# A change to a kernel

A Trainium2 kernel in Tile for eight cores. Each change is traced through the code before it is run; then its result is given, and at the end why.

## The inputs

From the reference program:

~~~python
kernel_name = 'mk_conv_seq_d1_conv_nchw384_r4_a9dfc2'
~~~

The reference program's inputs, by name, type and shape, before any split over the cores:

~~~text
x: bfloat16 [32, 96, 56, 56]
L0_conv_g1: bfloat16 [96]
L0_conv_b1: bfloat16 [96]
L0_conv_w_qkv: bfloat16 [96, 288]
L0_conv_b_qkv: bfloat16 [288]
L0_conv_w_proj: bfloat16 [96, 96]
L0_conv_b_proj: bfloat16 [96]
L0_conv_g2: bfloat16 [96]
L0_conv_b2: bfloat16 [96]
L0_conv_w_fc1: bfloat16 [96, 192]
L0_conv_b_fc1: bfloat16 [192]
L0_conv_w_fc2: bfloat16 [192, 96]
L0_conv_b_fc2: bfloat16 [96]
~~~

## The kernel

This version passes the check below.

~~~python
import numpy as np
import concourse.bass as bass
import concourse.tile as tile
from concourse import mybir
from concourse.libnrt import (
    PhysicalAddress,
    get_dma_mask_from_physical,
    logical_to_physical_core_id,
)
BF = mybir.dt.bfloat16
F32 = mybir.dt.float32
I32 = mybir.dt.int32
ACT = mybir.ActivationFunctionType
ALU = mybir.AluOpType
N_IMG = 4
C = 96
T = 3136
HP = 1792
BT = 392
PRE = "L0_conv_"
def input_shard_spec():
    return {"x": (("core_a", "core_b", "hbm"), None, None, None)}
def _constants():
    eye = np.eye(128, dtype=np.float32)
    center = np.eye(96, dtype=np.float32) - 1.0 / 96.0
    onehot = np.zeros((96, 7), np.float32)
    onehot[:, 3] = 1.0
    hmask = np.zeros((96, 4), np.float32)
    for p in range(96):
        hmask[p, (p // 8) % 4] = 1.0
    mj = np.zeros((96, 3, 64), np.float32)
    mi = np.zeros((96, 3, 4, 49), np.float32)
    reg = np.zeros((3, 49), np.int64)
    for r in range(7):
        for c in range(7):
            reg[0, r * 7 + c] = int(c >= 4)
            reg[1, r * 7 + c] = int(r >= 4)
            reg[2, r * 7 + c] = 2 * int(r >= 4) + int(c >= 4)
    for g in range(3):
        for t in range(3):
            for k in range(4):
                ind = (reg[t] == k).astype(np.float32)
                if not ind.any():
                    continue
                mj[32 * g + k, t, :49] = -100.0 * (1.0 - ind)
                mi[32 * g + k, t, :, :] = ind[None, :]
    return eye, center, onehot, hmask, mj.reshape(96, -1), mi.reshape(96, -1)
def kernel(tc, ins, outs):
    nc = tc.nc
    x_in = ins["x"]
    out = outs[0]
    P = lambda k: ins[PRE + k]
    stage = nc.dram_tensor("stage_in", [7, N_IMG, 2, C, T // 2], BF)
    from contextlib import ExitStack
    with ExitStack() as es:
        es.enter_context(nc.allow_low_precision(reason="bf16 activations"))
        const = es.enter_context(tc.tile_pool(name="const", bufs=1))
        sb = es.enter_context(tc.tile_pool(name="sb", bufs=2))
        dr = es.enter_context(tc.tile_pool(name="dr", bufs=2, space=bass.MemoryType.DRAM))
        psS = es.enter_context(tc.tile_pool(name="psS", bufs=2, space=bass.MemoryType.PSUM))
        psM = es.enter_context(tc.tile_pool(name="psM", bufs=4, space=bass.MemoryType.PSUM))
        def mm_psum(parts=128, cols=512, dt=F32):
            return psM.tile([parts, cols], dt, name="mm", tag="mm")
        xn = []
        for n in range(N_IMG):
            t = sb.tile([C, 56, 56], BF, name="xn")
            nc.sync.dma_start(out=t[:, 0:53, :], in_=x_in[n, :, 3:56, :])
            nc.sync.dma_start(out=t[:, 53:56, :], in_=x_in[n, :, 0:3, :])
            xn.append(t)
        eye, center, onehot, hmask, mj, mi = _constants()
        def const_load(name, arr, dt):
            src = nc.inline_tensor(arr, name=name + "_src")
            t = const.tile(list(arr.shape), dt, name=name)
            nc.gpsimd.dma_start(t[:], src[:])
            return t
        identb = const_load("identb", eye, BF)
        centf = const_load("centf", center, F32)
        oneh = const_load("oneh", onehot, BF)
        hm = const_load("hm", hmask, F32)
        mjt = const_load("mjt", mj, BF)
        mit = const_load("mit", mi, BF)
        def col_load(key, lo, hi):
            t16 = const.tile([hi - lo, 1], BF, name=f"{key}{lo}_h")
            nc.scalar.dma_start(out=t16[:], in_=P(key)[lo:hi].rearrange("(c o) -> c o", o=1))
            t = const.tile([hi - lo, 1], F32, name=f"{key}{lo}_f")
            nc.vector.tensor_copy(out=t[:], in_=t16[:])
            return t16, t
        wqkv_b = const.tile([C, 288], BF, name="wqkv_b")
        nc.scalar.dma_start(out=wqkv_b[:], in_=P("w_qkv")[:, :])
        wp = const.tile([C, C], BF, name="wp")
        nc.scalar.dma_start(out=wp[:], in_=P("w_proj")[:, :])
        w1_b = const.tile([C, 192], BF, name="w1_b")
        nc.scalar.dma_start(out=w1_b[:], in_=P("w_fc1")[:, :])
        w2a = const.tile([128, C], BF, name="w2a")
        nc.scalar.dma_start(out=w2a[:], in_=P("w_fc2")[0:128, :])
        w2b = const.tile([128, 2, C], BF, name="w2b")
        nc.vector.memset(w2b[:], 0.0)
        nc.scalar.dma_start(out=w2b[0:64, 0, :], in_=P("w_fc2")[128:192, :])
        nc.scalar.dma_start(out=w2b[64:128, 1, :], in_=P("w_fc2")[128:192, :])
        g1h, g1 = col_load("g1", 0, 96)
        b1h, b1 = col_load("b1", 0, 96)
        g2h, g2 = col_load("g2", 0, 96)
        b2h, b2 = col_load("b2", 0, 96)
        _, bq = col_load("b_qkv", 0, 96)
        _, bk = col_load("b_qkv", 96, 192)
        _, bv = col_load("b_qkv", 192, 288)
        _, bp = col_load("b_proj", 0, 96)
        _, bf1a = col_load("b_fc1", 0, 128)
        bf1b16 = const.tile([128, 1], BF, name="bf1b16")
        for h in range(2):
            nc.scalar.dma_start(out=bf1b16[64 * h:64 * h + 64, :],
                                in_=P("b_fc1")[128:192].rearrange("(c o) -> c o", o=1))
        _, bf2 = col_load("b_fc2", 0, 96)
        epsc = const.tile([128, 1], F32, name="epsc")
        nc.vector.memset(epsc[:], 1e-5)
        wgf = const.tile([C, 288], F32, name="wgf")
        nc.vector.tensor_scalar(out=wgf[:], in0=wqkv_b[:], scalar1=g1[:], scalar2=None, op0=ALU.mult)
        ps = mm_psum()
        nc.tensor.matmul(ps[0:96, 0:288], lhsT=centf[:], rhs=wgf[:], start=True, stop=True)
        wq = const.tile([C, 96], BF, name="wq")
        nc.vector.tensor_scalar(out=wq[:], in0=ps[0:96, 0:96], scalar1=8 ** -0.5, scalar2=None, op0=ALU.mult)
        wkv = const.tile([C, 192], BF, name="wkv")
        nc.vector.tensor_copy(out=wkv[:], in_=ps[0:96, 96:288])
        w1f = const.tile([C, 192], F32, name="w1f")
        nc.vector.tensor_scalar(out=w1f[:], in0=w1_b[:], scalar1=g2[:], scalar2=None, op0=ALU.mult)
        ps = mm_psum()
        nc.tensor.matmul(ps[0:96, 0:192], lhsT=centf[:], rhs=w1f[:], start=True, stop=True)
        w1 = const.tile([C, 192], BF, name="w1")
        nc.vector.tensor_copy(out=w1[:], in_=ps[0:96, 0:192])
        ps = mm_psum()
        for i in range(3):
            nc.tensor.matmul(ps[0:96, 2 * i:2 * i + 1], lhsT=wqkv_b[:, 96 * i:96 * i + 96], rhs=b1h[:],
                             start=True, stop=True)
        nc.tensor.matmul(ps[0:128, 8:9], lhsT=w1_b[:, 0:128], rhs=b2h[:], start=True, stop=True)
        nc.tensor.matmul(ps[0:64, 10:11], lhsT=w1_b[:, 128:192], rhs=b2h[:], start=True, stop=True)
        nc.tensor.matmul(ps[64:128, 10:11], lhsT=w1_b[:, 128:192], rhs=b2h[:], start=True, stop=True)
        qb = const.tile([C, 1], F32, name="qb")
        nc.vector.tensor_scalar(out=qb[:], in0=ps[0:96, 0:1], scalar1=bq[:], scalar2=8 ** -0.5,
                                op0=ALU.add, op1=ALU.mult)
        kb = const.tile([C, 1], F32, name="kb")
        nc.vector.tensor_scalar(out=kb[:], in0=ps[0:96, 2:3], scalar1=bk[:], scalar2=None, op0=ALU.add)
        vb = const.tile([C, 1], F32, name="vb")
        nc.vector.tensor_scalar(out=vb[:], in0=ps[0:96, 4:5], scalar1=bv[:], scalar2=None, op0=ALU.add)
        fb1a = const.tile([128, 1], F32, name="fb1a")
        nc.vector.tensor_scalar(out=fb1a[:], in0=ps[:, 8:9], scalar1=bf1a[:], scalar2=None, op0=ALU.add)
        fb1b = const.tile([128, 1], F32, name="fb1b")
        nc.vector.tensor_tensor(out=fb1b[:], in0=ps[:, 10:11], in1=bf1b16[:], op=ALU.add)
        wpf = const.tile([C, C], F32, name="wpf")
        nc.vector.tensor_copy(out=wpf[:], in_=wp[:])
        ps = mm_psum()
        nc.tensor.matmul(ps[0:96, 0:1], lhsT=wpf[:], rhs=vb[:], start=True, stop=True)
        pb = const.tile([C, 1], F32, name="pb")
        nc.vector.tensor_scalar(out=pb[:], in0=ps[0:96, 0:1], scalar1=bp[:], scalar2=None, op0=ALU.add)
        NB = 3
        kpads, vbds, pts = [], [], []
        for i in range(NB):
            t = const.tile([C, 8, 64], BF, name=f"kpad{i}")
            nc.gpsimd.memset(t[:], 0.0)
            kpads.append(t)
            t = const.tile([128, 4, 2, 12, 9], BF, name=f"vbd{i}")
            nc.gpsimd.memset(t[:], 0.0)
            nc.gpsimd.memset(t[0:49, :, 0, :, 8:9], 1.0)
            nc.gpsimd.memset(t[64:113, :, 1, :, 8:9], 1.0)
            vbds.append(t)
        NPT = 6
        for i in range(NPT):
            t = const.tile([128, 4 * 196 + 16], BF, name=f"pt{i}")
            nc.gpsimd.memset(t[:, 784:800], 1.0)
            pts.append(t)
        xss = []
        for i in range(2):
            t = const.tile([C, T + 16], BF, name=f"xs{i}")
            nc.gpsimd.memset(t[:, T:T + 16], 0.0)
            xss.append(t)
        def padded(name, num):
            ts = []
            for i in range(num):
                t = const.tile([C, 2, HP], BF, name=f"{name}{i}")
                nc.gpsimd.memset(t[:, :, 1568:HP], 0.0)
                ts.append(t)
            return ts
        xwp = padded("xw", 3)
        fp = padded("f", 2)
        xs2s = [const.tile([C, T], BF, name=f"xs2_{i}") for i in range(2)]
        qbds = []
        for i in range(2):
            t = const.tile([C, 4, T], BF, name=f"qbd{i}")
            (nc.vector if i == 0 else nc.gpsimd).memset(t[:], 0.0)
            qbds.append(t)
        ones = const.tile([C, 1], BF, name="ones")
        nc.vector.memset(ones[:], 1.0)
        def layernorm(src, dst, halves):
            nh = len(halves)
            nc_ = 14 * nh
            h0 = halves[0]
            x2 = sb.tile([C, nh, HP], BF, name=f"x2{nh}", bufs=3 - nh)
            for k in range(nh):
                nc.vector.tensor_tensor(out=x2[:, k], in0=src[:, h0 + k], in1=src[:, h0 + k], op=ALU.mult)
                yield
            st = mm_psum()
            for part, sv in enumerate((src[:, h0:h0 + nh], x2[:])):
                for k in range(nh):
                    v = sv[:, k].rearrange("p (a c) -> p c a", c=14)
                    for c in range(14):
                        col = part * nc_ + k * 14 + c
                        nc.tensor.matmul(st[:, col:col + 1], lhsT=v[:, c, :], rhs=ones[:], start=True, stop=True)
            ms = sb.tile([128, 56], F32, name="ms")
            nc.vector.tensor_scalar(out=ms[:, 0:2 * nc_], in0=st[:, 0:2 * nc_], scalar1=1.0 / 96, scalar2=None,
                                    op0=ALU.mult)
            yield
            var = sb.tile([128, 28], F32, name="var")[:, 0:nc_]
            sq = sb.tile([128, 28], F32, name="sq")[:, 0:nc_]
            y = sb.tile([128, 28], F32, name="y")[:, 0:nc_]
            r = sb.tile([128, 28], BF, name="rr")[:, 0:nc_]
            nc.vector.tensor_tensor(out=sq, in0=ms[:, 0:nc_], in1=ms[:, 0:nc_], op=ALU.mult)
            nc.vector.tensor_tensor(out=var, in0=ms[:, nc_:2 * nc_], in1=sq, op=ALU.subtract)
            nc.vector.tensor_scalar(out=var, in0=var, scalar1=0.0, scalar2=1e-5, op0=ALU.max, op1=ALU.add)
            nc.vector.tensor_scalar(out=y.bitcast(I32), in0=var.bitcast(I32), scalar1=1, scalar2=None,
                                    op0=ALU.logical_shift_right)
            nc.vector.tensor_scalar(out=y.bitcast(I32), in0=y.bitcast(I32), scalar1=-1.0,
                                    scalar2=float(0x5F3759DF), op0=ALU.mult, op1=ALU.add)
            for it in range(3):
                nc.vector.tensor_tensor(out=sq, in0=y, in1=y, op=ALU.mult)
                nc.vector.scalar_tensor_tensor(out=sq, in0=sq, scalar=-0.5, in1=var, op0=ALU.mult, op1=ALU.mult)
                nc.vector.scalar_tensor_tensor(out=r if it == 2 else y, in0=sq, scalar=1.5, in1=y,
                                               op0=ALU.add, op1=ALU.mult)
            rd = dr.tile([nh, 112, 14], BF, name=f"rd{nh}")
            nc.sync.dma_start(out=rd[:].rearrange("h p c -> p h c"),
                              in_=r[0:112].rearrange("p (h c) -> p h c", h=nh))
            rb = sb.tile([C, nh, 1568], BF, name=f"rb{nh}", bufs=3 - nh)
            nc.sync.dma_start(out=rb[:], in_=rd[:].rearrange("h p c -> (h p c)").partition_broadcast(C))
            yield
            yield
            for k in range(nh):
                q = slice((h0 + k) * 1568, (h0 + k) * 1568 + 1568)
                nc.vector.tensor_tensor(out=dst[:, q], in0=src[:, h0 + k, 0:1568], in1=rb[:, k], op=ALU.mult)
                yield
        def permute(n):
            xw = xwp[n % 3]
            ds = [xw[:, h, 0:1568].rearrange("p (wr wc r c) -> p wr wc r c", wr=4, wc=8, r=7) for h in range(2)]
            s = xn[n][:].rearrange("p (wr r) c -> p wr r c", r=7)
            for wr in range(8):
                o_ = ds[wr // 4][:, wr % 4, 0:7].rearrange("p w r c -> p r w c")
                i_ = s[:, wr, :, 3:52].rearrange("p r (w c) -> p r w c", c=7)
                if n == 0 and wr % 2:
                    nc.vector.tensor_copy(out=o_, in_=i_)
                else:
                    nc.gpsimd.tensor_copy(out=o_, in_=i_)
                if wr % 2:
                    yield
            for h in range(2):
                nc.gpsimd.tensor_copy(out=ds[h][:, :, 7, :, 0:4], in_=s[:, 4 * h:4 * h + 4, :, 52:56])
                nc.gpsimd.tensor_copy(out=ds[h][:, :, 7, :, 4:7], in_=s[:, 4 * h:4 * h + 4, :, 0:3])
            yield
        cnt = {"b": 0, "pt": 0}
        def qproj(n, xs):
            qt = sb.tile([C, T], BF, name="qt", bufs=1)
            for b in range(8):
                ps = mm_psum()
                nc.tensor.matmul(ps[0:96, 0:BT], lhsT=wq[:], rhs=xs[:, b * BT:b * BT + BT], start=True, stop=True)
                nc.scalar.activation(out=qt[:, b * BT:(b + 1) * BT], in_=ps[0:96, 0:BT], func=ACT.Identity,
                                     bias=qb[:])
                if b % 4 == 3:
                    hs = slice((b - 3) * BT, (b + 1) * BT)
                    for r in range(4):
                        for g in range(3):
                            rows = slice(32 * g + 8 * r, 32 * g + 8 * r + 8)
                            nc.sync.dma_start(out=qbds[n % 2][rows, r, hs], in_=qt[rows, hs])
                yield
        WINS = [[(dp * 4 + y), (dp * 4 + 2 + y)] for dp in range(2) for y in range(2)]
        kps, vs, ops, ons, ots, ptg = {}, {}, {}, {}, {}, {}
        def kv(i):
            n, wr = divmod(i, 8)
            xs, t0 = xss[n % 2], wr * BT
            kp, vbd = kpads[i % NB], vbds[i % NB]
            ps = mm_psum()
            nc.tensor.matmul(ps[0:96, 0:BT], lhsT=wkv[:, 0:96], rhs=xs[:, t0:t0 + BT], start=True, stop=True)
            nc.vector.tensor_copy(out=kp[:, :, 0:49], in_=ps[0:96, 0:BT].rearrange("p (w j) -> p w j", j=49))
            ps = mm_psum()
            for pr in range(4):
                for w in range(2):
                    win = WINS[pr][w]
                    nc.tensor.matmul(ps[64 * w:64 * w + 64, 96 * pr:96 * pr + 96],
                                     lhsT=xs[:, t0 + win * 49:t0 + win * 49 + 64], rhs=wkv[:, 96:192],
                                     start=True, stop=True)
            for w in range(2):
                s = slice(64 * w, 64 * w + 49)
                (nc.vector.tensor_copy if w else nc.scalar.copy)(
                    out=vbd[s, :, w, :, 0:8], in_=ps[s, 0:384].rearrange("p (a h d) -> p a h d", a=4, h=12))
        def scores(i, g):
            n, wr = divmod(i, 8)
            qbd, t0, kp = qbds[n % 2], wr * BT, kpads[i % NB]
            S = psS.tile([128, 2, 512], F32, name="S")
            gs = slice(32 * g, 32 * g + 32)
            for pr in range(4):
                for w in range(2):
                    win = WINS[pr][w]
                    o = S[64 * w:64 * w + 64, pr // 2, (pr % 2) * 196:(pr % 2) * 196 + 196]
                    mt = (1 if wr == 7 else -1) if win < 7 else (2 if wr == 7 else 0)
                    nc.tensor.matmul(o, lhsT=kp[gs, win, :], rhs=qbd[gs, :, t0 + win * 49:t0 + win * 49 + 49],
                                     start=True, stop=(mt < 0))
                    if mt >= 0:
                        nc.tensor.matmul(o, lhsT=mjt[gs, mt * 64:mt * 64 + 64],
                                         rhs=mit[gs, mt * 196:mt * 196 + 196], start=False, stop=True)
            pt = pts[(3 * i + g) % NPT]
            nc.scalar.activation(out=pt[:, 0:784].rearrange("p (a c) -> p a c", a=2), in_=S[:, :, 0:392],
                                 func=ACT.Exp)
            ptg[i, g] = pt
        def pv(i, g):
            if g == 0:
                ops[i] = mm_psum()
            ov = ops[i][:, 0:432].rearrange("p (a w h e) -> p a w h e", a=2, w=2, h=12)
            for dp in range(2):
                for h in range(4 * g, 4 * g + 4):
                    for y in range(2):
                        pr = dp * 2 + y
                        c0 = pr * 196 + (h % 4) * 49
                        nc.tensor.matmul(ov[64 * y:64 * y + 64, dp, :, h, :], lhsT=ptg[i, g][:, c0:c0 + 64],
                                         rhs=vbds[i % NB][:, pr, :, h, :], start=True, stop=True)
        def norm(i):
            o2 = ops.pop(i)[:, 0:432].rearrange("p (b e) -> p b e", e=9)
            rs = sb.tile([128, 48], F32, name="rs", bufs=3)
            nc.vector.reciprocal(out=rs[:].rearrange("p (b o) -> p b o", o=1), in_=o2[:, :, 8:9])
            on = sb.tile([128, 4, 96], BF, name="on", bufs=3)
            nc.vector.tensor_tensor(out=on[:].rearrange("p a (h d) -> p (a h) d", d=8), in0=o2[:, :, 0:8],
                                    in1=rs[:].rearrange("p (b o) -> p b o", o=1).to_broadcast([128, 48, 8]),
                                    op=ALU.mult)
            ons[i] = on
        def transp(i):
            pt_ = mm_psum(128, 512, BF)
            on = ons.pop(i)
            for a in range(4):
                nc.tensor.transpose(pt_[0:96, 128 * a:128 * a + 128], on[:, a, :], identb[:])
            ot = sb.tile([C, BT], BF, name="ot", bufs=3)
            nc.scalar.copy(out=ot[:].rearrange("p (w i) -> p w i", i=49),
                           in_=pt_[0:96, :].rearrange("p (w i) -> p w i", i=64)[:, :, 0:49])
            ots[i] = ot
        def proj(i):
            n, wr = divmod(i, 8)
            hs = (wr // 4, slice(wr % 4 * BT, wr % 4 * BT + BT))
            ps = mm_psum()
            nc.tensor.matmul(ps[0:96, 0:BT], lhsT=wp[:], rhs=ots.pop(i)[:], start=True, stop=True)
            nc.vector.scalar_tensor_tensor(out=fp[n % 2][:, hs[0], hs[1]], in0=ps[0:96, 0:BT], scalar=pb[:],
                                           in1=xwp[n % 3][:, hs[0], hs[1]], op0=ALU.add, op1=ALU.add)
        def ln2(n, half):
            yield from layernorm(fp[n % 2], xs2s[n % 2], [half])
        def mlp(n, half):
            f, xs2 = fp[n % 2], xs2s[n % 2]
            ow = sb.tile([C, 28, 56], BF, name="ow")
            h1s, h2s = {}, {}
            def up(bp2):
                t0 = half * 1568 + bp2 * 784
                hb = mm_psum()
                for k in range(2):
                    ha = mm_psum()
                    nc.tensor.matmul(ha[:, 0:BT], lhsT=w1[:, 0:128], rhs=xs2[:, t0 + k * BT:t0 + k * BT + BT],
                                     start=True, stop=True)
                    nc.tensor.matmul(hb[64 * k:64 * k + 64, 0:BT], lhsT=w1[:, 128:192],
                                     rhs=xs2[:, t0 + k * BT:t0 + k * BT + BT], start=True, stop=True)
                    h1 = sb.tile([128, BT], BF, name="h1", bufs=4)
                    nc.scalar.activation(out=h1[:], in_=ha[:, 0:BT], func=ACT.Gelu, bias=fb1a[:])
                    h1s[bp2, k] = h1
                h2 = sb.tile([128, BT], BF, name="h2", bufs=2)
                nc.scalar.activation(out=h2[:], in_=hb[:, 0:BT], func=ACT.Gelu, bias=fb1b[:])
                h2s[bp2] = h2
            def down(bp2):
                for k in range(2):
                    tt = bp2 * 784 + k * BT
                    ps = mm_psum()
                    nc.tensor.matmul(ps[0:96, 0:BT], lhsT=w2a[:], rhs=h1s[bp2, k][:], start=True, stop=False)
                    nc.tensor.matmul(ps[0:96, 0:BT], lhsT=w2b[:, k, :], rhs=h2s[bp2][:], start=False, stop=True)
                    o = sb.tile([C, BT], BF, name="o", bufs=3)
                    nc.vector.scalar_tensor_tensor(out=o[:], in0=ps[0:96, 0:BT], scalar=bf2[:],
                                                   in1=f[:, half, tt:tt + BT], op0=ALU.add, op1=ALU.add)
                    lr = (bp2 * 2 + k) * 7
                    d = ow[:, lr:lr + 7, :]
                    sv = o[:].rearrange("p (w r c) -> p r w c", w=8, r=7)
                    nc.gpsimd.tensor_copy(out=d[:, :, 3:52].rearrange("p r (w c) -> p r w c", c=7),
                                          in_=sv[:, :, 0:7, :])
                    nc.gpsimd.tensor_copy(out=d[:, :, 52:56], in_=sv[:, :, 7, 0:4])
                    nc.gpsimd.tensor_copy(out=d[:, :, 0:3], in_=sv[:, :, 7, 4:7])
            up(0)
            yield
            up(1)
            yield
            down(0)
            yield
            down(1)
            emit_out(n, half, ow)
        groups = [list(range(8))]
        tcc = es.enter_context(tc.collective(replica_groups=groups, shared_outs=[stage[:]], sems=2 * N_IMG))
        def rows_out(imgs, half):
            if half == 0:
                return [((0, 28), (3, 31))]
            return [((0, 25), (31, 56)), ((25, 28), (0, 3))]
        def emit_out(n, half, ow):
            ch = n * 2 + half
            if ow is not None:
                for (a0, a1), (i0, i1) in rows_out(n, half):
                    nc.sync.dma_start(out=out[n, :, i0:i1, :], in_=ow[:, a0:a1, :])
            for arm in tc.SwitchCoreId([mybir.EngineType.Pool, mybir.EngineType.SP], n=256):
                rank = arm.logical % 8
                base = arm.logical - rank
                phys = [logical_to_physical_core_id(base + r, arm.node_id_4) for r in range(8)]
                pa = PhysicalAddress.from_phys(phys[0], node_id=arm.node_id_4)
                if rank:
                    if ow is not None:
                        tcc.remote_dma(stage[rank - 1, n, half], ow[:].rearrange("p a b -> p (a b)"),
                                       remote_sem=tcc.sems[ch], pid=pa.pnc, routing_id=pa.rid,
                                       dma_engine_mask=get_dma_mask_from_physical(phys[rank], phys[0]))
                elif ch > 0:
                    if ch == 1:
                        tcc.wait_entry_barrier(synchronizes=[stage[:]])
                    pn, ph = divmod(ch - 1, 2)
                    inc = sum(bin(get_dma_mask_from_physical(phys[r], phys[0])).count("1") for r in range(1, 8))
                    tcc.wait_inc(tcc.sems[ch - 1], inc, acquire=[stage[:, pn, ph]])
                    for (a0, a1), (i0, i1) in rows_out(pn, ph):
                        dst = out[:, :, i0:i1, :].rearrange("(r m) c a b -> m c r (a b)", m=4)[pn, :, 1:8, :]
                        src = stage[:, pn, ph, :, a0 * 56:a1 * 56].rearrange("r c t -> c r t")
                        nc.sync.dma_start(out=dst, in_=src)
        def prep(n):
            yield from layernorm(xwp[n % 3], xss[n % 2], [0, 1])
            yield from qproj(n, xss[n % 2])
        def drain(g):
            for _ in g:
                pass
        def step(g, k=1):
            for _ in range(k):
                next(g, None)
        NBAND = 8 * N_IMG
        prev_half = []
        def slot(i, extra):
            live = i < NBAND
            if live:
                scores(i, 0)
            if i:
                pv(i - 1, 2)
                norm(i - 1)
            if i + 1 < NBAND:
                kv(i + 1)
            if live:
                scores(i, 1)
            extra()
            if i:
                transp(i - 1)
            if live:
                pv(i, 0)
                scores(i, 2)
            extra()
            if i:
                proj(i - 1)
            if live:
                pv(i, 1)
        with tc.manual_schedule(engines={mybir.EngineType.Activation, mybir.EngineType.PE, mybir.EngineType.DVE}):
            drain(permute(0))
            drain(prep(0))
            drain(permute(1))
            kv(0)
            nxt = iter(())
            lns = iter(())
            for i in range(NBAND + 1):
                n, b = divmod(i, 8)
                if b == 0 and n + 1 < N_IMG:
                    nxt = prep(n + 1)
                if b == 1 and n + 2 < N_IMG:
                    drain(permute(n + 2))
                lns = ln2(n, 0) if b == 5 else ln2(n - 1, 1) if b == 1 and n else lns
                def extra():
                    step(nxt)
                    step(lns)
                slot(i, extra)
                if b == 7 and n < N_IMG:
                    drain(nxt)
                if b == 4 and n:
                    drain(lns)
                    drain(mlp(n - 1, 1))
                if b == 7 and n < N_IMG:
                    drain(lns)
                    drain(mlp(n, 0))
            drain(ln2(N_IMG - 1, 1))
            drain(mlp(N_IMG - 1, 1))
            emit_out(N_IMG, 0, None)
~~~

## The check

Each version is built for the chip and then run in the instruction-level simulator with its race detector on. The run must end, and the outputs must be finite and agree with the reference within bounds. A version can fail by a data race, a semaphore race, a deadlock, NaN or inf, wrong values, a read of memory that it has not written, or a refusal by the build. The simulator fills memory that was never written with NaN and refuses most reads of bytes that still belong to an earlier tile. Tile gives a tile its slot at its first write; tiles of one tag take their slots in the order in which the code first writes them, while other ready work may be reordered; a deadlock over slots is found when the kernel is built. The race detector takes semaphore waits and drains, with what follows from them, as order. Queue order serves between TensorE's matmuls and transposes, except in the row-tile case below; on another engine it does not order a compute instruction's write after an earlier compute instruction's read, whatever the distance. It also counts as data races, when nothing orders them, two engines on one PSUM bank and 32-partition quadrant, reads included; two matmuls from different row tiles of one tiling mode into one bank and quadrant; and two Pool instructions in which different Q7 cores both read or both write the same 16 partitions, the cores being counted from each operand's start partition. A wait on an engine's compute instruction covers its earlier compute instructions. Most reads of SBUF or PSUM bytes last written under another tensor's name are refused, padding included.

## Change 1, to the kernel above

~~~diff
--- before.py
+++ after.py
@@ -185,11 +185,10 @@
         qbds = []
         for i in range(2):
             t = const.tile([C, 4, T], BF, name=f"qbd{i}")
-            (nc.vector if i == 0 else nc.gpsimd).memset(t[:], 0.0)
             qbds.append(t)
         ones = const.tile([C, 1], BF, name="ones")
         nc.vector.memset(ones[:], 1.0)
-        def layernorm(src, dst, halves):
+        def layernorm(src, dst, halves, fast=False):
             nh = len(halves)
             nc_ = 14 * nh
             h0 = halves[0]
@@ -212,18 +211,24 @@
             sq = sb.tile([128, 28], F32, name="sq")[:, 0:nc_]
             y = sb.tile([128, 28], F32, name="y")[:, 0:nc_]
             r = sb.tile([128, 28], BF, name="rr")[:, 0:nc_]
-            nc.vector.tensor_tensor(out=sq, in0=ms[:, 0:nc_], in1=ms[:, 0:nc_], op=ALU.mult)
-            nc.vector.tensor_tensor(out=var, in0=ms[:, nc_:2 * nc_], in1=sq, op=ALU.subtract)
-            nc.vector.tensor_scalar(out=var, in0=var, scalar1=0.0, scalar2=1e-5, op0=ALU.max, op1=ALU.add)
-            nc.vector.tensor_scalar(out=y.bitcast(I32), in0=var.bitcast(I32), scalar1=1, scalar2=None,
-                                    op0=ALU.logical_shift_right)
-            nc.vector.tensor_scalar(out=y.bitcast(I32), in0=y.bitcast(I32), scalar1=-1.0,
-                                    scalar2=float(0x5F3759DF), op0=ALU.mult, op1=ALU.add)
-            for it in range(3):
-                nc.vector.tensor_tensor(out=sq, in0=y, in1=y, op=ALU.mult)
-                nc.vector.scalar_tensor_tensor(out=sq, in0=sq, scalar=-0.5, in1=var, op0=ALU.mult, op1=ALU.mult)
-                nc.vector.scalar_tensor_tensor(out=r if it == 2 else y, in0=sq, scalar=1.5, in1=y,
-                                               op0=ALU.add, op1=ALU.mult)
+            eng = nc.vector if fast else nc.gpsimd
+            eng.tensor_tensor(out=sq, in0=ms[:, 0:nc_], in1=ms[:, 0:nc_], op=ALU.mult)
+            eng.tensor_tensor(out=var, in0=ms[:, nc_:2 * nc_], in1=sq, op=ALU.subtract)
+            eng.tensor_scalar(out=var, in0=var, scalar1=0.0, scalar2=1e-5, op0=ALU.max, op1=ALU.add)
+            eng.tensor_scalar(out=y.bitcast(I32), in0=var.bitcast(I32), scalar1=-0.5,
+                              scalar2=float(0x5F3759DF), op0=ALU.mult, op1=ALU.add)
+            if not fast:
+                eng.tensor_scalar(out=var, in0=var, scalar1=-0.5, scalar2=None, op0=ALU.mult)
+            for it in range(2):
+                o = r if it == 1 else y
+                eng.tensor_tensor(out=sq, in0=y, in1=y, op=ALU.mult)
+                if fast:
+                    eng.scalar_tensor_tensor(out=sq, in0=sq, scalar=-0.5, in1=var, op0=ALU.mult, op1=ALU.mult)
+                    eng.scalar_tensor_tensor(out=o, in0=sq, scalar=1.5, in1=y, op0=ALU.add, op1=ALU.mult)
+                else:
+                    eng.tensor_tensor(out=sq, in0=sq, in1=var, op=ALU.mult)
+                    eng.tensor_scalar(out=sq, in0=sq, scalar1=1.5, scalar2=None, op0=ALU.add)
+                    eng.tensor_tensor(out=o, in0=sq, in1=y, op=ALU.mult)
             rd = dr.tile([nh, 112, 14], BF, name=f"rd{nh}")
             nc.sync.dma_start(out=rd[:].rearrange("h p c -> p h c"),
                               in_=r[0:112].rearrange("p (h c) -> p h c", h=nh))
@@ -260,12 +265,17 @@
                 nc.tensor.matmul(ps[0:96, 0:BT], lhsT=wq[:], rhs=xs[:, b * BT:b * BT + BT], start=True, stop=True)
                 nc.scalar.activation(out=qt[:, b * BT:(b + 1) * BT], in_=ps[0:96, 0:BT], func=ACT.Identity,
                                      bias=qb[:])
-                if b % 4 == 3:
+                cs = slice(b * BT, b * BT + BT)
+                if n == 0:
+                    for r in range(4):
+                        nc.vector.tensor_scalar(out=qbds[0][:, r, cs], in0=qt[:, cs], scalar1=hm[:, r:r + 1],
+                                                scalar2=None, op0=ALU.mult)
+                elif b % 4 == 3:
                     hs = slice((b - 3) * BT, (b + 1) * BT)
                     for r in range(4):
-                        for g in range(3):
-                            rows = slice(32 * g + 8 * r, 32 * g + 8 * r + 8)
-                            nc.sync.dma_start(out=qbds[n % 2][rows, r, hs], in_=qt[rows, hs])
+                        v = [t.rearrange("(g r d) t -> r g d t", g=3, r=4)[r]
+                             for t in (qbds[n % 2][:, r, hs], qt[:, hs])]
+                        nc.sync.dma_start(out=v[0], in_=v[1])
                 yield
         WINS = [[(dp * 4 + y), (dp * 4 + 2 + y)] for dp in range(2) for y in range(2)]
         kps, vs, ops, ons, ots, ptg = {}, {}, {}, {}, {}, {}
@@ -379,14 +389,7 @@
                                           in_=sv[:, :, 0:7, :])
                     nc.gpsimd.tensor_copy(out=d[:, :, 52:56], in_=sv[:, :, 7, 0:4])
                     nc.gpsimd.tensor_copy(out=d[:, :, 0:3], in_=sv[:, :, 7, 4:7])
-            up(0)
-            yield
-            up(1)
-            yield
-            down(0)
-            yield
-            down(1)
-            emit_out(n, half, ow)
+            return up, down, ow
         groups = [list(range(8))]
         tcc = es.enter_context(tc.collective(replica_groups=groups, shared_outs=[stage[:]], sems=2 * N_IMG))
         def rows_out(imgs, half):
@@ -419,64 +422,84 @@
                         src = stage[:, pn, ph, :, a0 * 56:a1 * 56].rearrange("r c t -> c r t")
                         nc.sync.dma_start(out=dst, in_=src)
         def prep(n):
-            yield from layernorm(xwp[n % 3], xss[n % 2], [0, 1])
+            yield from layernorm(xwp[n % 3], xss[n % 2], [0, 1], fast=(n == 0))
             yield from qproj(n, xss[n % 2])
         def drain(g):
             for _ in g:
                 pass
-        def step(g, k=1):
-            for _ in range(k):
-                next(g, None)
         NBAND = 8 * N_IMG
-        prev_half = []
-        def slot(i, extra):
+        def slot(i, extra, ups):
             live = i < NBAND
+            ups = list(ups)
+            while ups:
+                ups.pop(0)()
             if live:
                 scores(i, 0)
-            if i:
+            if 0 <= i - 1 < NBAND:
                 pv(i - 1, 2)
                 norm(i - 1)
+            if 0 <= i - 2:
+                proj(i - 2)
             if i + 1 < NBAND:
                 kv(i + 1)
             if live:
                 scores(i, 1)
+                pv(i, 0)
             extra()
-            if i:
+            if live:
+                scores(i, 2)
+            if 0 <= i - 1 < NBAND:
                 transp(i - 1)
             if live:
-                pv(i, 0)
-                scores(i, 2)
+                pv(i, 1)
             extra()
-            if i:
-                proj(i - 1)
-            if live:
-                pv(i, 1)
         with tc.manual_schedule(engines={mybir.EngineType.Activation, mybir.EngineType.PE, mybir.EngineType.DVE}):
             drain(permute(0))
-            drain(prep(0))
+            p0 = prep(0)
+            for _ in range(7):
+                next(p0, None)
+            kv(0)
+            p0n = 0
             drain(permute(1))
-            kv(0)
-            nxt = iter(())
-            lns = iter(())
-            for i in range(NBAND + 1):
+            nc.gpsimd.memset(qbds[1][:], 0.0)
+            work = []
+            pending = []
+            def queue(g, start):
+                work.append([start, g])
+            queue(p0, 0)
+            for i in range(NBAND + 2):
                 n, b = divmod(i, 8)
                 if b == 0 and n + 1 < N_IMG:
-                    nxt = prep(n + 1)
+                    queue(prep(n + 1), i)
                 if b == 1 and n + 2 < N_IMG:
                     drain(permute(n + 2))
-                lns = ln2(n, 0) if b == 5 else ln2(n - 1, 1) if b == 1 and n else lns
+                if b == 6 and n < N_IMG:
+                    queue(ln2(n, 0), i)
+                if b == 2 and 1 <= n < N_IMG:
+                    queue(ln2(n - 1, 1), i)
+                ups = []
+                if b == 1 and n:
+                    blk = ([(n - 2, 1)] if n > 1 else []) + [(n - 1, 0)]
+                    for it in blk:
+                        if it[0] < N_IMG:
+                            up, down, ow = mlp(*it)
+                            ups += [lambda up=up: up(0), lambda up=up: up(1)]
+                            pending += [lambda down=down: down(0),
+                                        lambda down=down, it=it, ow=ow: (down(1), emit_out(*it, ow))]
                 def extra():
-                    step(nxt)
-                    step(lns)
-                slot(i, extra)
-                if b == 7 and n < N_IMG:
-                    drain(nxt)
-                if b == 4 and n:
-                    drain(lns)
-                    drain(mlp(n - 1, 1))
-                if b == 7 and n < N_IMG:
-                    drain(lns)
-                    drain(mlp(n, 0))
+                    for w in list(work):
+                        if w[0] <= i and next(w[1], 1) == 1:
+                            work.remove(w)
+                    if pending:
+                        pending.pop(0)()
+                if ups:
+                    for w in list(work):
+                        pass
+                slot(i, extra, ups)
+            while pending:
+                pending.pop(0)()
             drain(ln2(N_IMG - 1, 1))
-            drain(mlp(N_IMG - 1, 1))
+            up, down, ow = mlp(N_IMG - 1, 1)
+            up(0), up(1), down(0), down(1)
+            emit_out(N_IMG - 1, 1, ow)
             emit_out(N_IMG, 0, None)
~~~

### Trace

1. The hunks in order.
   - The two `qbd` memsets leave the constants block.
   - `layernorm` gains `fast`. Its rsqrt runs on Pool when not fast, with two Newton trips and no shift instruction.
   - `qproj` fills `qbds[0]` for n=0 with masked VectorE writes using `hm`. For n>0 it uses one DMA per `r` through a partition-splitting rearrange.
   - `mlp` returns `up, down, ow` (tags `h1` bufs=4, `h2` bufs=2, `ow` bufs=2, `mm` bufs=4).
   - `prep` passes `fast`.
   - `slot` takes `ups` and runs them first, delays `proj` by one more band, and reorders `pv` and `transp`.
   - Ahead of the main loop the code advances `p0` seven times and clears `qbds[1]` on Pool; the loop queues generators in `work` and downs in `pending`.

2. Rsqrt numerics. The old code shifted the bits right by one, multiplied by -1 and added the magic constant. The new code multiplies the integer bits by -0.5 and adds the same constant, so it yields the same seed up to fp32 rounding. Two Newton trips from a seed about 3% off leave roughly 5e-6, below bf16 resolution. In the non-fast branch `var` is prescaled by -0.5 after the seed is taken, so `sq*var + 1.5` is the same expression. This closes.

3. Can Pool take these operands? `ms` is SBUF, written by VectorE from `st`. `var`, `sq`, `y` and `r` are SBUF. No PSUM operand reaches Pool, which the Trainium skill's PSUM page forbids. Every operand starts at partition 0, so each Q7 core rereads its own 16 partitions.

4. Who zeroes `qbds` now? For n=0, `hm[:, r:r + 1]` multiplies all 96 rows of `qt[:, cs]` into `qbds[0][:, r, cs]`. Over r=0..3 and b=0..7 this covers the whole tile, with zeros off the mask. For n=2 only the masked rows are rewritten, so the zeros stay. `qbds[1]` is cleared by `nc.gpsimd.memset(qbds[1][:], 0.0)` before `prep(1)` is queued. Coverage closes; the order of `qbds[0]` remains to be counted.

5. Is `qbds[0]` written before `scores(0, 0)`? The yields of `layernorm` with halves [0, 1] are two in the `x2` loop (1, 2), one after `ms` (3), two after the `rb` DMA (4, 5), and two in the `dst` loop (6, 7). `for _ in range(7): next(p0, None)` therefore stops at the seventh yield, just after `dst` for k=1. `xss[0]` is complete, so `kv(0)` is sound, but `qproj` has not been entered. No `qt` exists and no `qbds[0]` byte has been written.

6. What comes between there and slot 0? The lines are `kv(0)`, `drain(permute(1))`, the memset of `qbds[1]`, `queue(p0, 0)`, and at i=0 `queue(prep(1), 0)`. Queueing advances nothing. `slot(0, extra, [])` has no ups, so its first call is `scores(0, 0)`, whose matmul has `rhs=qbd[gs, :, t0 + win * 49:t0 + win * 49 + 49]` with `qbd = qbds[0]` and t0=0. The first `extra()` comes after `scores(i, 1)` and `pv(i, 0)`. Only there does `next(w[1], 1)` enter `qproj` at b=0 and write columns 0..391.

7. Does anything else write that tile under that name earlier? The only writers of `qbds[0]` are the `qproj` lines; the removed memset had been the other. So `scores(0, 0)` and `scores(0, 1)` read columns 0..391 with no write before them in program order. A dependency tracker fed in that order makes the later masked write follow the read instead of feeding it, and PE stays in written order under `manual_schedule`. This is a read of memory never written, on every schedule; the tile does not even have a slot at that read.

8. Later bands. Slot 0 has two `extra` calls, writing blocks 0 and 1 before slot 1 reads block 1. Slot 1 writes blocks 2 and 3, and so on. The fault is confined to band 0, groups 0 and 1. For `prep(1)`, 15 yields fit in the 16 extras of slots 0..7, and `kv(8)` in slot 7 needs only the first seven.

9. Slots of `h1` under the grouped ups. At i=9, `blk` is [(0, 0)]: four `h1` and two `h2`, which fits. At i=17, `blk` is [(0, 1), (1, 0)], so four `up` calls make eight `h1` writes on four slots, while the matching `down` calls sit in `pending` at least until the `extra` calls of that slot. The fifth Gelu needs the first `h1` released by `down(0)`. On PE, the third and fourth `up` hold hb, ha, ha and hb, which are all four `mm` slots, and the next `ha` waits for a Gelu stuck behind the fifth. `down(0)` lies later on PE. This is a slot cycle, and i=25 and i=33 repeat it.

10. The DMA rearrange `"(g r d) t -> r g d t"` leaves dims (g, d, t), with d stepping one partition as a non-leading dim on both SBUF sides. The Trainium skill's DMA page says the DGE takes partitions from dim 0 only and mis-addresses such a pattern, though it builds. It first runs for n=1, after band 0.

11. The delayed `proj(i - 2)`. Band 3 is projected in slot 5 and `ln2(n, 0)` is queued at b=6. Band 7 is projected in slot b=1 of the next image and `ln2(n - 1, 1)` is queued at b=2. `ots` has three buffers. The order holds.

12. Ranking. The read of `qbds[0]` in `scores(0, 0)` is certain and is the earliest fault in traced order. The `h1`/`mm` slot cycle at i=17 is also certain under the fixed order and would be reported at build if the unwritten read were let through to that stage. The DMA pattern comes third. The forecast is a refused read of never-written memory, with deadlock as the close alternative.

Verdict before the run: it reads memory that it has not written, or goes out of bounds (chance of passing: 3 in 100).

### Result

The version deadlocked.

~~~text
concourse.bass_interp.DeadlockException: Deadlock detected!
Tile h1_3083 (needed by I-3084, InstActivation from kernel.py::371) is waiting for a slot of tag 'h1' (without tag= or offset=, a tile's tag is its name) of pool 'sb' (bufs=4); all of that tag's slots are held by h1_3057, h1_3062, h1_3070, h1_3075.
Tile mm_3093 (needed by I-3094, InstMatmult from kernel.py::366) is waiting for a slot of tag 'mm' (without tag= or offset=, a tile's tag is its name) of pool 'psM' (bufs=4); all of that tag's slots are held by mm_2996, mm_3079, mm_3080, mm_3085.
If the tiles on a line above must be live at the same time, raise bufs= for their tag or give some of them another tag.
Core 0, ins I-3089, InstActivation from kernel.py::371 deadlocked waiting for instruction I-3084, InstActivation from kernel.py::371 to start in instruction I-3089
Core 0, ins I-3091, InstActivation from kernel.py::374 deadlocked waiting for instruction I-3089, InstActivation from kernel.py::371 to start in instruction I-3091
Core 0, ins I-3095, InstMatmult from kernel.py::368 deadlocked waiting for instruction I-3094, InstMatmult from kernel.py::366 to start in instruction I-3095
Core 0, ins I-3097, InstActivation from kernel.py::371 deadlocked waiting for instruction I-3094, InstMatmult from kernel.py::366 to complete in instruction I-3097
Core 0, ins I-3097, InstActivation from kernel.py::371 deadlocked waiting for instruction I-3089, InstActivation from kernel.py::371 to start in instruction I-3097
Core 0, ins I-3097, InstActivation from kernel.py::371 deadlocked waiting for instruction I-3091, InstActivation from kernel.py::374 to start in instruction I-3097
Core 0, ins I-3099, InstMatmult from kernel.py::366 deadlocked waiting for instruction I-3095, InstMatmult from kernel.py::368 to start in instruction I-3099
Core 0, ins I-3100, InstMatmult from kernel.py::368 deadlocked waiting for instruction I-3094, InstMatmult from kernel.py::366 to start in instruction I-3100
[cut]
~~~

## Trying a fix

Step 9 found it: h1_3083 waits behind h1_3057 to h1_3075. For `mm`, mm_2996 is likely `ops[16]`, a holder step 9 omits. Eight `h1`, four `h2` must live. Steps 5 and 10 hold; step 11 misses `permute(3)` overwriting `xwp[0]` before `proj(7)`.

~~~diff
--- before.py
+++ after.py
@@ -274,7 +274,7 @@
                     hs = slice((b - 3) * BT, (b + 1) * BT)
                     for r in range(4):
-                        v = [t.rearrange("(g r d) t -> r g d t", g=3, r=4)[r]
-                             for t in (qbds[n % 2][:, r, hs], qt[:, hs])]
-                        nc.sync.dma_start(out=v[0], in_=v[1])
+                        for g in range(3):
+                            rows = slice(32 * g + 8 * r, 32 * g + 8 * r + 8)
+                            nc.sync.dma_start(out=qbds[n % 2][rows, r, hs], in_=qt[rows, hs])
                 yield
         WINS = [[(dp * 4 + y), (dp * 4 + 2 + y)] for dp in range(2) for y in range(2)]
@@ -368,8 +368,8 @@
                     nc.tensor.matmul(hb[64 * k:64 * k + 64, 0:BT], lhsT=w1[:, 128:192],
                                      rhs=xs2[:, t0 + k * BT:t0 + k * BT + BT], start=True, stop=True)
-                    h1 = sb.tile([128, BT], BF, name="h1", bufs=4)
+                    h1 = sb.tile([128, BT], BF, name="h1", bufs=8)
                     nc.scalar.activation(out=h1[:], in_=ha[:, 0:BT], func=ACT.Gelu, bias=fb1a[:])
                     h1s[bp2, k] = h1
-                h2 = sb.tile([128, BT], BF, name="h2", bufs=2)
+                h2 = sb.tile([128, BT], BF, name="h2", bufs=4)
                 nc.scalar.activation(out=h2[:], in_=hb[:, 0:BT], func=ACT.Gelu, bias=fb1b[:])
                 h2s[bp2] = h2
@@ -457,5 +457,5 @@
             drain(permute(0))
             p0 = prep(0)
-            for _ in range(7):
+            for _ in range(8):
                 next(p0, None)
             kv(0)
@@ -472,5 +472,5 @@
                 if b == 0 and n + 1 < N_IMG:
                     queue(prep(n + 1), i)
-                if b == 1 and n + 2 < N_IMG:
+                if b == 2 and n + 2 < N_IMG:
                     drain(permute(n + 2))
                 if b == 6 and n < N_IMG:
~~~

Four ups now fit without a `down`, and `mm` drains through the Gelus. The eighth `next` writes block 0 of `qbds[0]` before `scores(0, 0)`; `permute(n + 2)` follows the last delayed `proj`; each DMA steps partitions only in dim 0. The added buffers take 4800 bytes per partition, and a rough total near 206000 stays under 208 KiB. An untested Pool operation on the integer view is the main remaining risk. Chance of passing: 80 in 100.

The patched version passed the check.

The run confirms that the deadlock is gone and that the version passes in the simulator; it was not run on a chip. The patch cures the fault by giving the grouped `up` calls the buffers they need. It gives up the single DMA per `r` and runs `permute(n + 2)` one band later. The hunks for `qbds[0]`, the DMA rows and `permute` were not tested alone, so none is proven.

## Why change 1 failed

A tile takes its slot at its first write, tiles of one tag in written order, so a producer that finds every slot held closes a cycle when the consumer that would free one is queued behind work that waits for that producer. The check's statement gives the rule. Before the change, `drain(mlp(...))` ran two `up` calls and then both `down` calls, so four `h1` and two `h2` sufficed. More `mm` slots alone would not open it: `pv(17, 0)` needs an Exp queued behind the waiting Gelu.

On a chip. The build stops while the instructions are being ordered, so no program exists and nothing reaches a chip.

The trace in hindsight. Step 12 went wrong. Step 9 had the cycle, certain at `i=17`, yet "if the unwritten read were let through" ranked it second. The check says that a slot deadlock is found when the kernel is built; a refused read belongs to the later simulator run. It was assumed without support that the build would stop at the unwritten tile.

Step 9 also miscounts the `mm` holders. The fourth `up` writes ha before hb, so its hb holds nothing; the fourth slot is likely `ops[16]`, which `norm(16)` frees only later in slot 17.

Step 11 is false in "The order holds". At `i=9`, `drain(permute(n + 2))` fills `xwp[0]` before slot 9 runs `proj(7)`, which reads `xwp[0]` as residual. The patched version moves it to `b == 2`.

Steps 5 to 7 count correctly; the patched version advances `p0` eight times. Step 10's pattern is gone there, replaced by a loop over `g`. None of these three faults was shown by a run.

To carry over. When a change batches producers ahead of consumers that used to alternate with them, count the tiles of each tag live before the first consumer on every in-order engine. Rank a slot cycle, found at build, above any fault that only the simulator run can show.
